# A change to a kernel

A Trainium2 kernel in Tile. Each change is traced through the code before it is run; then its result is given, and at the end why.

## The inputs

From the reference program:

~~~python
kernel_name = 'mk_prb_d2_jaxref_r8_13e44b'
~~~

The reference program's inputs, by name, type and shape:

~~~text
L0_attn_x: float32 [16, 256, 256]
L0_attn_w_qkv: float32 [256, 768]
L0_attn_w_out: float32 [256, 256]
L0_ffn_wq_gate: int32 [704, 256]
L0_ffn_s_gate: float32 [704]
L0_ffn_wq_up: int32 [704, 256]
L0_ffn_s_up: float32 [704]
L0_ffn_wq_down: int32 [256, 704]
L0_ffn_s_down: float32 [256]
L1_attn_Wq: float32 [16, 16, 16]
L1_attn_Wdkv: float32 [16, 64, 16]
L1_attn_Wuk: float32 [16, 64, 16]
L1_attn_Wuv: float32 [16, 64, 16]
L1_attn_ln_g: float32 [16, 64]
L1_attn_ln_b: float32 [16, 64]
L1_attn_Wo_h: float32 [16, 16, 16]
L1_attn_Wo: float32 [256, 256]
L1_attn_bo: float32 [256]
L1_ffn_gate_w: float32 [256, 32]
L1_ffn_wg: float32 [32, 256, 96]
L1_ffn_wu: float32 [32, 256, 96]
L1_ffn_wd: float32 [32, 96, 256]
L1_ffn_sg: float32 [256, 192]
L1_ffn_su: float32 [256, 192]
L1_ffn_sd: float32 [192, 256]
~~~

## The kernel

This version passes the check below. Parts that the changes do not touch are left out, as marked.

~~~python
from contextlib import ExitStack
import concourse.bass as bass
import concourse.tile as tile
from concourse import mybir
from concourse.bass import ds
from concourse.masks import make_identity
from concourse._compat import with_exitstack
F32 = mybir.dt.float32
F32R = mybir.dt.float32r
BF = mybir.dt.bfloat16
HP = mybir.dt.float16
I32 = mybir.dt.int32
# ... lines 13 to 15 left out
AX = mybir.AxisListType
PSUM = bass.MemoryType.PSUM
DRAM = bass.MemoryType.DRAM
P = 128
E = 256
H = 16
HID = 704
NEXP = 32
FE = 96
FS = 192
TOPK = 6
# ... lines 27 to 33 left out
ET = mybir.EngineType
# ... lines 35 to 37 left out
FIRST = 4
R0 = 3
TAIL = (0, 2, 0, 1, 0, 2, 0, 1, 2)
class Ctx:
    pass
def pause(n):
    for _ in range(n):
        yield
# ... lines 46 to 52 left out
def split_bf3(nc, pool, dst, src, tag, eng=None):
# ... lines 54 to 108 left out
        nc.gpsimd.iota(tmp, pattern=[[1, 16], [16, 8]], base=0, channel_multiplier=0)
    else:
        nc.gpsimd.iota(tmp, pattern=[[1, 128]], base=0, channel_multiplier=0)
    nc.vector.tensor_copy(natf, tmp)
    ps = psp.tile([P, 512], F32, tag="pj", name="mk_ps", bufs=7)
# ... lines 114 to 134 left out
def load_hl(nc, wp, tp, src, shape, name, parts=P):
# ... lines 136 to 151 left out
            ps = psp.tile([P, 512], F32, tag="pj", name="wq_ps", bufs=7)
# ... lines 153 to 162 left out
            ps = psp.tile([P, 512], F32, tag="pj", name="wq_ps", bufs=7)
# ... lines 164 to 191 left out
def usual(nc, tp, psp, w, flag):
# ... lines 193 to 201 left out
    ones = tp.tile([P, P], F32, name="us_ones")
# ... lines 203 to 211 left out
    ps = psp.tile([P, 512], F32, tag="pj", name="us_ps", bufs=7)
# ... lines 213 to 217 left out
    ps = psp.tile([P, 512], F32, tag="pj", name="us_ps2", bufs=7)
# ... lines 219 to 223 left out
def setup_l1(nc, wp, tp, psp, c, w):
    bm = tp.tile([P, 8], F32, name="bm")
    nc.vector.memset(bm, 1.0)
    nc.gpsimd.affine_select(out=bm, in_=bm, pattern=[[-16, 8]], compare_op=ALU.is_ge, fill=0.0, base=0, channel_multiplier=1)
    nc.gpsimd.affine_select(out=bm, in_=bm, pattern=[[16, 8]], compare_op=ALU.is_ge, fill=0.0, base=15, channel_multiplier=-1)
# ... lines 229 to 237 left out
    def rows(name):
# ... lines 239 to 267 left out
    ps = psp.tile([P, 512], F32, tag="pj", name="l1ps", bufs=7)
# ... lines 269 to 283 left out
        ps = psp.tile([P, 512], F32, tag="pj", name="l1ps", bufs=7)
# ... lines 285 to 288 left out
            ps = psp.tile([P, 512], F32, tag="pj", name="l1ps", bufs=7)
# ... lines 290 to 292 left out
            ps = psp.tile([P, 512], F32, tag="pj", name="l1ps", bufs=7)
# ... lines 294 to 296 left out
            ps = psp.tile([P, 512], F32, tag="pj", name="l1ps", bufs=7)
# ... lines 298 to 316 left out
        ps = psp.tile([P, 512], F32, tag="pj", name="l1ps", bufs=7)
# ... lines 318 to 320 left out
        ps = psp.tile([P, 512], F32, tag="pj", name="l1ps", bufs=7)
# ... lines 322 to 341 left out
class Attn:
# ... lines 343 to 345 left out
        self.sb, self.ps, self.pt, self.dr = pools
# ... lines 347 to 360 left out
            ps = self.ps.tile([P, 512], F32, tag="pj", name="S", bufs=7)
# ... lines 362 to 378 left out
        ps = self.ps.tile([P, 512], F32, tag="pj", name="mps", bufs=7)
# ... lines 380 to 392 left out
    def values(self, b, u):
# ... lines 394 to 400 left out
            ps = self.ps.tile([P, 512], F32, tag="pj", name="T", bufs=7)
# ... lines 402 to 436 left out
        if self.layer == 0:
            dst = ot.rearrange("p (j g f i) -> p g f j i", j=16, g=4, f=2)[:, hh]
# ... lines 439 to 441 left out
    def normalized(self, b):
        nc = self.nc
        ot = self.ot.pop(b)
        d = self.dr.tile([E, E], F32, tag="od", name="od")
        dn = self.dr.tile([H, E], F32, tag="dn", name="dn")
# ... lines 447 to 452 left out
        yield from pause(WAIT[0])
        den = self.sb.tile([P, 32], F32, tag="den", name="den")
        nc.sync.dma_start(den, dn.rearrange("j (a x) -> (j a) x", a=8))
        yield from pause(WAIT[1])
        nc.vector.reciprocal(den, den)
        yield from pause(WAIT[2])
        di = self.dr.tile([H, E], F32, tag="di", name="di")
# ... lines 460 to 462 left out
        yield from pause(WAIT[3])
        rd = self.sb.tile([P, 2, E], F32, tag="rdl", name="rdl")
        dv = di.rearrange("(c j) x -> c j x", c=2)
        for cc in range(2):
            nc.sync.dma_start(rd[:, cc], dv[cc].unsqueeze(1).to_broadcast([8, 16, E]))
        yield from pause(WAIT[4])
        nc.gpsimd.tensor_tensor(out=od, in0=od, in1=rd, op=ALU.mult)
# ... lines 470 to 473 left out
        yield from split_steps(nc, hi, lo, od, nc.gpsimd)
        self.od[b] = hi, lo
    def tokens(self, b, t):
        nc = self.nc
        ot = self.ot[b]
        ps = self.ps.tile([P, 512], F32, tag="pj", name="otp", bufs=7)
# ... lines 480 to 487 left out
        on = self.od[b][:, t].rearrange("p (h d) -> p h d", d=16)
        nc.vector.tensor_tensor(
            out=on.rearrange("p (c g) d -> p g c d", c=4), in0=pv[:, :, :, 0:16],
            in1=rec.unsqueeze(3).to_broadcast([P, 4, 4, 16]), op=ALU.mult,
        )
def weave(main, fill, lead=0):
    out, done = list(fill[:lead]), 0
    fill = fill[lead:]
    for n, u in enumerate(main):
        upto = len(fill) * n // len(main)
        out += fill[done:upto] + [u]
        done = upto
    return out + fill[done:]
class Line:
    def __init__(self, needs):
        self.open, self.begun, self.needs = {}, set(), needs
    def step(self):
        for key in [k for k, g in self.open.items() if next(g, self) is self]:
            del self.open[key]
    def run(self, units):
        for f, *a in units:
            name = f"{f.__name__}{f.__self__.layer}" if hasattr(f, "__self__") else f.__name__
            need = self.needs[name](*a) if name in self.needs else ()
            self.step()
            assert all(k in self.begun for k in need if k[1] >= 0), (name, a)
            while any(k in self.open for k in need):
                self.step()
            self.begun.add((name, *a))
            g = f(*a)
            if g is not None and next(g, self) is not self:
                self.open[(name, *a)] = g
    def finish(self, keep=()):
        while any(k[0] not in keep for k in self.open):
            self.step()
NEEDS = dict(
# ... lines 523 to 525 left out
    ffn_gu=lambda b, ch: [("prep_t", b)],
    raw_load=lambda b, n: [("qk", b, n)],
    v_load=lambda b: [("vproj", b), ("values0", b - 2, 7)],
    ffn_dn=lambda b: [("ffn_gu", b, 5), ("ffn_gu", b, 4)],
    maxrows0=lambda b: [("scores0", b, 7)],
    values0=lambda b, u: [("maxrows0", b)],
    normalized0=lambda b: [("values0", b, 7), ("normalized0", b - 1)],
    outproj=lambda b: [("normalized0", b), ("ffn_dn", b)],
    l1_ln=lambda b: [("outproj", b), ("ffn_dn", b), ("l1_xs", b - 1)],
# ... lines 535 to 540 stand in the diff
    sh_gu=lambda b, ch: [("l1_t", b), ("sh_dn", b - 1)],
    sh_dn=lambda b: [("sh_gu", b, 0), ("sh_gu", b, 1)],
    load=lambda b: [("l1_k", b), ("values1", b - 3, 7)],
    load_v=lambda b: [("l1_gv", b, 1), ("values1", b - 3, 7)],
    maxrows1=lambda b: [("scores1", b, 7)],
    values1=lambda b, u: [("maxrows1", b)],
    tokens1=lambda b, t: [("values1", b, 7)],
    norm_t=lambda b: [("tokens1", b, 0), ("tokens1", b, 1)],
    proj=lambda b: [("norm_t", b), ("sh_dn", b)],
)
def load_stacks(nc, q, k, qd, kd):
    for i in range(6):
        for t, d, term in ((q, qd, QT), (k, kd, KT)):
            nc.sync.dma_start(t[16 * i : 16 * i + 16], d[term[i]].rearrange("(j d) t -> d j t", d=16))
def body(tc, nc, c, w, g, general):
# ... lines 556 to 562 stand in the diff
    def pool(stack_, name, bufs=1, **kw):
        return stack_.enter_context(tc.tile_pool(name=name, bufs=bufs, reuse_waits="tile", **kw))
    ps = pool(ctx, "ps", space=PSUM)
    def pj(name):
        return ps.tile([P, 512], F32, tag="pj", name=name, bufs=7)
    wa = pool(ca, "wa")
# ... lines 569 to 572 left out
    for i in range(nst + 1):
        v = wa.tile([P, 2 * H, 32], F32, name=f"v{i}")
        nc.gpsimd.memset(v[:, :, 16:32], 1.0)
        vs.append(v)
# ... lines 577 to 579 left out
    at0 = Attn(nc, c, 0, lambda b: sets[b % nst][0], lambda b: sets[b % nst][1], lambda b: vs[b % nst], (sa, ps, pt, dr), 0.25, general)
    at1 = Attn(nc, c, 1, lambda b: sets1[b % len(sets1)][0], lambda b: sets1[b % len(sets1)][1], lambda b: vs1[b % len(sets1)], (sa, ps, pt, dr), 0.125)
    st = [dict() for _ in range(NB)]
# ... lines 583 to 585 left out
    def x_load(b):
        st[b]["xi"] = sb.tile([P, 2, E], F32, tag="xi", name="xi")
        nc.sync.dma_start(st[b]["xi"], xf[:, 2 * b : 2 * b + 2, :])
    def prep_ln(b):
        s = st[b]
        s["xn"] = sb.tile([P, 2, E], F32, tag="xn", name="xn")
        yield from layernorm(nc, sb, s["xn"], s["xi"], c, "a")
    def prep_t(b):
# ... lines 594 to 596 left out
        p_ = pj("tps")
        for k in range(2):
            for t in range(2):
                nc.tensor.transpose(p_[:, k * E + t * P : k * E + t * P + P], s["xn"][:, t, k * P : k * P + P], c.ident)
        yield
        yield from split_steps(nc, s["hi"], s["lo"], p_.rearrange("p (k x) -> p k x", k=2))
    def qk(b, n):
        s = st[b]
        d = dr.tile([3, E, E], BF, tag=f"qk{n}", name=f"qk{n}")
        s3 = sb.tile([P, 3, 2, E], BF, tag="s3", name="s3", bufs=2)
        pq = pj("pq")
# ... lines 608 to 613 left out
        yield from split_bf3(nc, sb, s3.rearrange("p t f x -> p t (f x)"), pq, "bf3")
        nc.sync.dma_start(d.rearrange("t (f p) x -> p t f x", p=P), s3)
        s[f"qk{n}"] = d
    def raw_load(b, n):
# ... lines 618 to 623 left out
    def vproj(b):
        s = st[b]
        v = sb.tile([P, 2, E], F32, tag="t2", name="vt", bufs=2)
        pv = pj("pv")
# ... lines 628 to 635 left out
        s["vd"] = dr.tile([E, E], F32, tag="vd", name="vd")
# ... lines 637 to 648 left out
    def gated(n, p_, ah, al, func_scale, up_scale):
        g = sb.tile([P, E], F32, tag="g", name="g", bufs=3)
        nc.scalar.activation(g[:n], p_[:n, 0:E], AF.Silu, scale=func_scale)
        yield
        if up_scale is None:
            nc.vector.tensor_tensor(out=g[:n], in0=p_[:n, E:512], in1=g[:n], op=ALU.mult)
# ... lines 655 to 658 left out
    def ffn_gu(b, ch):
# ... lines 660 to 676 left out
        py = pj("py")
# ... lines 678 to 689 left out
    def outproj(b):
        s = st[b]
        hi, lo = at0.od.pop(b)
        py = pj("pyo")
# ... lines 694 to 699 left out
    def l1_ln(b):
# ... lines 701 to 705 left out
    def l1_t(b):
# ... lines 707 to 710 left out
        p_ = pj("tps")
# ... lines 712 to 718 left out
    def l1_gate(b):
# ... lines 720 to 726 left out
    def l1_route(b):
# ... lines 728 to 732 left out
        sc = sb.tile([P, 2, NEXP], F32, tag="sc", name="sc")
        nc.vector.tensor_scalar(sc, pg[:, 0 : 2 * NEXP].rearrange("p (t e) -> p t e", t=2), 1.0, None, ALU.add)
        nc.vector.reciprocal(sc, sc)
        yield
        ti = sb.tile([P, 2, 8], U32, tag="ti", name="ti")
        sm = sb.tile([P, 2], F32, tag="sm", name="sm")
        tw = meta[:, 2 * b : 2 * b + 2, 8:16]
        for t in range(2):
            nc.vector.max(out=tw[:, t], in_=sc[:, t])
            nc.vector.max_index(out=ti[:, t], in_max=tw[:, t], in_values=sc[:, t])
        nc.vector.tensor_copy(meta[:, 2 * b : 2 * b + 2, 0:TOPK], ti[:, :, 0:TOPK])
        yield
        nc.vector.tensor_reduce(sm, tw[:, :, 0:TOPK], AX.X, ALU.add)
        nc.vector.tensor_scalar(sm, sm, 1e-20, None, ALU.add)
        nc.vector.reciprocal(sm, sm)
        nc.vector.tensor_tensor(out=tw, in0=tw, in1=sm.unsqueeze(2).to_broadcast([P, 2, 8]), op=ALU.mult)
        yield
        nc.sync.dma_start(xnd[b][:, :, E:ROW], meta[:, 2 * b : 2 * b + 2])
    def l1_gv(b, t):
        s = st[b]
        xn = s["xn1"]
        p_ = pj("pgv")
        tk = slice(t * P, t * P + P)
        for k in range(2):
            mm3(nc, p_[:, k * E : k * E + E], s["h1"][:, k, tk], s["l1"][:, k, tk], c.gv[0][:, k], c.gv[1][:, k], True, True)
        yield
        rs = sb.tile([P, H], F32, tag="rs1", name="rs1", bufs=2)
        pk = p_.rearrange("p (k u x) -> p k u x", k=2, u=2)
# ... lines 761 to 763 left out
        nc.vector.tensor_tensor(out=z, in0=pk[:, :, 0], in1=xn[:, t].rearrange("p (k x) -> p k x", k=2), op=ALU.mult)
        nc.vector.tensor_reduce(rs, z.rearrange("p k (h d) -> p (k h) d", d=16), AX.X, ALU.add)
        nc.vector.tensor_scalar(rs, rs, 1.0 / 64, EPS, ALU.mult, ALU.add)
        yield
        nc.gpsimd.tensor_tensor(out=rs, in0=rs, in1=c.mhalf[:, 0:H], op=ALU.pow)
        yield from pause(WPOW)
        xh = xn[:, t].rearrange("p (h d) -> p h d", d=16)
        nc.gpsimd.tensor_tensor(out=xh, in0=xh,
                                in1=rs.unsqueeze(2).to_broadcast([P, H, 16]), op=ALU.mult)
        nc.vector.tensor_tensor(out=v1, in0=v1, in1=rs.unsqueeze(2).to_broadcast([P, H, 16]), op=ALU.mult)
        yield
        nc.gpsimd.tensor_tensor(out=v1, in0=v1, in1=c.vb.rearrange("p (h d) -> p h d", d=16), op=ALU.add)
# ... lines 776 to 779 left out
    def l1_xs(b):
        s = st[b]
        s["sh"] = sa.tile([P, 2, E], F32R, tag="onh", name="xsh")
        s["sl"] = sa.tile([P, 2, E], F32R, tag="onl", name="xsl")
        p_ = pj("tps")
        for k in range(2):
            for t in range(2):
                nc.tensor.transpose(p_[:, k * E + t * P : k * E + t * P + P], s["xn1"][:, t, k * P : k * P + P], c.ident)
        yield
        yield from split_steps(nc, s["sh"], s["sl"], p_.rearrange("p (k x) -> p k x", k=2))
    def l1_k(b):
        s = st[b]
        k3 = sb.tile([P, 3, 2, E], BF, tag="s3", name="k3", bufs=2)
        kf = sb.tile([P, 2, E], F32, tag="t2", name="kf", bufs=2)
        p_ = pj("pk1")
        for k in range(2):
            mm3(nc, p_[:, k * E : k * E + E], c.mk[0][:, k], c.mk[1][:, k], s["sh"][:, k], s["sl"][:, k], True, True)
        yield
        for k in range(2):
            nc.scalar.activation(kf[:, k], p_[:, k * E : k * E + E], AF.Identity, bias=c.ab[:, k : k + 1])
        yield from split_bf3(nc, sb, k3.rearrange("p t f x -> p t (f x)"), kf.rearrange("p k x -> p (k x)"), "bf3", nc.gpsimd)
        nc.sync.dma_start(kd1[b].rearrange("t (f p) x -> p t f x", p=P), k3)
    def sh_gu(b, ch):
# ... lines 803 to 806 left out
        p_ = pj("psh")
        cols = slice(ch * FE, ch * FE + FE)
        for i in range(2):
            for k in range(2):
                mm3(nc, p_[:FE, i * E : i * E + E], c.sgu[0][:, i, k, cols], c.sgu[1][:, i, k, cols], s["h1"][:, k], s["l1"][:, k], k == 0, k == 1)
        yield
        yield from gated(FE, p_, s["sah"][:, ch], s["sal"][:, ch], 1.0, None)
    def sh_dn(b):
        s = st[b]
        p_ = pj("psd")
        for t in range(2):
            for ch in range(2):
                tk = slice(t * P, t * P + P)
                mm3(nc, p_[:, t * E : t * E + E], s["sah"][:, ch, tk], s["sal"][:, ch, tk], c.sdn[0][:, ch], c.sdn[1][:, ch], ch == 0, ch == 1)
        yield
        nc.vector.tensor_tensor(out=s["x"], in0=s["x"], in1=p_.rearrange("p (t x) -> p t x", t=2), op=ALU.add)
        yield
        nc.gpsimd.tensor_tensor(out=s["x"], in0=s["x"], in1=c.bo.unsqueeze(1).to_broadcast([P, 2, E]), op=ALU.add)
        yield
# ... lines 826 to 939 stand in the diff
            bounds_check=bound, oob_is_err=False,
        )
        if group in groups:
            tc.declare_no_dep(ins.ins, group=group, reason="every slot is written once")
        groups.setdefault(group, []).append(ins.ins)
        tc.add_to_no_dep_group(group, ins.ins)
    def after_all(ins, group, first):
        if first is None:
            for g in groups[group]:
                tc.add_manual_dep(ins, g.name, mybir.DependencyInfo(mybir.DependencyClass.Sync, mybir.DependencyReason.DATA), reason="scattered rows")
        else:
            tc.add_manual_dep(ins, first.name, mybir.DependencyInfo(mybir.DependencyClass.NoSync, mybir.DependencyReason.DATA), reason="scattered rows")
        return first or ins
    def rows(b):
        xr = s2.tile([P, 2, ROW], F32, tag="xrow", name="xrow", bufs=3)
        nc.sync.dma_start(xr, xnd[b])
        for t in range(2):
            yield
# ... lines 958 to 965 stand in the diff
    def load_v(b):
        nc.sync.dma_start(vs1[b % len(sets1)], vd1[b])
    def norm_t(b):
        p_ = pj("tps")
        on = at1.od.pop(b)
        for t in range(2):
            for k in range(2):
                nc.tensor.transpose(p_[:, k * E + t * P : k * E + t * P + P], on[:, t, k * P : k * P + P], c.ident)
# ... lines 974 to 976 left out
        yield from split_steps(nc, hi, lo, p_.rearrange("p (k x) -> p k x", k=2))
        on_[b] = hi, lo
    def proj(b):
# ... lines 980 to 982 left out
        py = pj("pyo")
# ... lines 984 to 988 left out
        nc.vector.tensor_tensor(out=xt, in0=xt, in1=py.rearrange("p (t x) -> p t x", t=2), op=ALU.add)
        yield
        nc.sync.dma_start(x2d[b], xt)
    def weights(e):
        for e2 in range(e, min(e + 2, NEXP)):
            nc.sync.dma_start(gul[:, e2, :, 0:FE].bitcast(F32), w["wg"][e2].rearrange("(k p) f -> p k f", p=P))
            nc.sync.dma_start(gul[:, e2, :, FE : 2 * FE].bitcast(F32), w["wu"][e2].rearrange("(k p) f -> p k f", p=P))
        nc.sync.dma_start(dnl[:, e : e + 2].bitcast(F32), w["wd"][e : e + 2].rearrange("e f n -> f e n"))
    def units(*lists):
        return [u for u in lists if 0 <= u[1] < NB]
    line = Line(dict(
        NEEDS,
        load=lambda b: NEEDS["load"](b) + ([("values0", NB - 1 - (NB - 1 - b) % 2, 7)] if b < 2 else [("reorder", NB - 1, 3)]),
        load_v=lambda b: NEEDS["load_v"](b) + ([("values0", NB - 1 - (NB - 1 - b) % 2, 7)] if b < 2 else [("l1_gv", NB - 1, 1)]),
    ))
    with ExitStack() as cs:
        tp = pool(cs, "setup", side="right")
# ... lines 1006 to 1011 left out
    sb = pool(cl, "sb")
    def ticks(i):
        main = []
        for u in range(8):
            main += units((at1.scores, i, u), (at1.values, i - 1 - (u < 2), (u + 6) % 8), *([(load, i + 1)] if u == 3 else []), *([(load_v, i)] if u == 4 else []))
        fill = units((at1.tokens, i - 2, 0), (at1.tokens, i - 2, 1), (norm_t, i - 2), (proj, i - 2))
        return main, fill, units((at1.maxrows, i))
    if general:
        for b in range(NB):
# ... lines 1021 to 1027 stand in the diff
                line.finish()
        first = 0
    else:
        order.enter_context(tc.manual_schedule(engines={ET.PE, ET.Activation, ET.DVE, ET.Pool, ET.SP}))
        early = {(NB, 1): [(load, 0)], (NB + 1, 1): [(at1.maxrows, 0), (load, 1)]}
        early[NB + 1, 0] = [u for u in ticks(0)[0] if u[0] is not load]
        for i in range(1, FIRST):
            main, fill, end = ticks(i)
            us = weave(main, fill) + end
            half = len(us) // 2
            early[NB + 1 + i, 0], early[NB + 1 + i, 1] = us[:half], us[half:]
        for i in range(-2, NB + 5):
            mains = [
                units(*((at0.scores, i - 1, u) for u in range(8))),
# ... lines 1042 to 1048 stand in the diff
            ]
            for half, (main, fill) in enumerate(zip(mains, fills)):
                line.run(weave(main + early.get((i, half), []), fill))
        line.finish(("scores1", "maxrows1", "values1", "tokens1", "norm_t", "proj"))
        order.close()
        order.enter_context(tc.manual_schedule(engines={ET.PE, ET.Activation, ET.DVE, ET.Pool}))
        first = FIRST
    cl.close()
# ... lines 1057 to 1072 stand in the diff
        for b in range(NB):
            for f, *a in ((load,), (load_v,), *((at1.scores, u) for u in range(8)), (at1.maxrows,), *((at1.values, u) for u in range(8)), (at1.tokens, 0), (at1.tokens, 1),
                          (norm_t,), (proj,)):
                line.run([(f, b, *a)])
                line.finish()
# ... lines 1078 to 1091 stand in the diff
    order.close()
    ca.close()
    ce = ExitStack()
    order.enter_context(tc.manual_schedule(engines={ET.PE} if general else {ET.PE, ET.Activation, ET.DVE}))
    wh = pool(ce, "w3")
    s3 = pool(ce, "s3", 2)
    guh = wh.tile([P, NEXP, 2, 2 * FE], F32R, name="guh")
    dnh = wh.tile([FE, NEXP, E], F32R, name="dnh")
    def split_w(e):
        for hi, lo in ((guh[:, e], gul[:, e]), (dnh[:, e], dnl[:, e])):
            nc.scalar.copy(hi, lo.bitcast(F32))
            nc.vector.tensor_tensor(out=lo, in0=lo.bitcast(F32), in1=hi.bitcast(F32), op=ALU.subtract)
    mt = {}
    G = 4
    def fetch(i):
# ... lines 1107 to 1109 left out
        ins = nc.sync.dma_start(xg, xs_d[i * P : (i + G) * P, :].rearrange("(g p) e -> p g e", p=P)).ins
        mt["first"] = after_all(ins, "x", mt.get("first"))
        _, er = nc.values_load_multi_w_load_instructions(
            te_row[0:1, i : i + G], engines=[ET.PE], min_val=0, max_val=min(i + G - 1, NEXP - 1),
            skip_runtime_bounds_check_because="the tile's expert is clamped on chip, and no tile comes before its expert's number",
        )
        d6 = s3.tile([P, G, TOPK], F32, tag="d6", name="d6")
        d1 = s3.tile([P, G], F32, tag="d1", name="d1")
        di = s3.tile([P, G], I32, tag="di", name="di", bufs=6)
        eq = s3.tile([P, G, TOPK], F32, tag="eq", name="eq")
        nc.vector.tensor_tensor(out=eq, in0=xg[:, :, E : E + TOPK], in1=te_bc[:, i : i + G].unsqueeze(2).to_broadcast([P, G, TOPK]), op=ALU.is_equal)
        nc.vector.tensor_tensor(out=d6, in0=eq, in1=rk.unsqueeze(1).to_broadcast([P, G, TOPK]), op=ALU.mult)
        nc.vector.tensor_reduce(d1, d6, AX.X, ALU.add)
        nc.vector.tensor_tensor(out=di, in0=d1, in1=xg[:, :, E + TOPK], op=ALU.add)
        wt = s3.tile([P, G], F32, tag="wt", name="wt", bufs=6)
        nc.vector.tensor_tensor(out=d6, in0=eq, in1=xg[:, :, E + 8 : E + 8 + TOPK], op=ALU.mult)
        nc.vector.tensor_reduce(wt, d6, AX.X, ALU.add)
        for g in range(G):
            mt[i + g] = dict(x=xg[:, g], er=er[g], di=di[:, g : g + 1], w=wt[:, g : g + 1])
    def transpose_x(i):
        s = mt[i]
        p_ = pj("tp")
        for k in range(2):
            nc.tensor.transpose(p_[:, k * P : k * P + P], s["x"][:, k * P : k * P + P], c.ident)
        s["hi"] = s3.tile([P, 2, P], F32R, tag="mh", name="mh")
        s["lo"] = s3.tile([P, 2, P], F32R, tag="ml", name="ml")
        split_hl(nc, s["hi"], s["lo"], p_[:, 0:E].rearrange("p (k t) -> p k t", k=2))
    def gate_up(i):
        s = mt[i]
        pg = pj("pg")
        for k in range(2):
            mm3(nc, pg[:, 0 : 2 * FE], s["hi"][:, k], s["lo"][:, k], guh[:, ds(s["er"], 1), k, :], gul[:, ds(s["er"], 1), k, :], k == 0, k == 1)
        s["a"] = s3.tile([P, FE], F32, tag="a", name="a")
        nc.scalar.activation(s["a"], pg[:, 0:FE], AF.Silu)
        nc.vector.tensor_tensor(out=s["a"], in0=pg[:, FE : 2 * FE], in1=s["a"], op=ALU.mult)
# ... lines 1145 to 1151 left out
    def down(i):
        s = mt.pop(i)
        py = pj("py")
        mm3(nc, py[:, 0:E], s["ah"], s["al"], dnh[:, ds(s["er"], 1), :], dnl[:, ds(s["er"], 1), :], True, True)
        y = s3.tile([P, E], F32, tag="my", name="my", bufs=6)
        nc.scalar.activation(y, py[:, 0:E], AF.Copy, scale=s["w"])
        scatter(y, s["di"], y_d, TOPK * T - 1, "y")
    for i in range(-8, NTL + 2):
        if 0 <= i + 6 < NEXP:
            split_w(i + 6)
        for f, j in ((fetch, i + 8), (transpose_x, i + 2), (gate_up, i + 1), (transpose_a, i), (down, i - 1)):
# ... lines 1163 to 1168 stand in the diff
    for b in range(NB):
        xt = s4.tile([P, 2, E], F32, tag="xt", name="xt")
        nc.sync.dma_start(xt, x2d[b])
        for t in range(2):
# ... lines 1173 to 1179 stand in the diff
                for r in range(TOPK + 1):
                    nc.tensor.matmul(p_[:, 0:E], lhsT=c.ident, rhs=yt[:, r] if r < TOPK else xt[:, t], start=r == 0, stop=r == TOPK)
                nc.scalar.copy(xt[:, t], p_[:, 0:E])
            else:
                eng = (nc.vector, nc.gpsimd)[who]
# ... lines 1185 to 1190 stand in the diff
    ctx: ExitStack, tc: tile.TileContext,
    x, w_qkv, w_out, wq_gate, s_gate, wq_up, s_up, wq_down, s_down,
    Wq, Wdkv, Wuk, Wuv, ln_g, ln_b, Wo_h, Wo, bo,
    gate_w, wg, wu, wd, sg, su, sd, out, dbg=None,
):
    nc = tc.nc
    w = dict(w_qkv=w_qkv, w_out=w_out, wq_gate=wq_gate, s_gate=s_gate, wq_up=wq_up, s_up=s_up, wq_down=wq_down,
             s_down=s_down, Wq=Wq, Wdkv=Wdkv, Wuk=Wuk, Wuv=Wuv, ln_g=ln_g, ln_b=ln_b, Wo_h=Wo_h, Wo=Wo, bo=bo,
             gate_w=gate_w, wg=wg, wu=wu, wd=wd, sg=sg, su=su, sd=sd)
    g = Ctx()
    NB = g.NB = x.shape[0]
    NT = g.NT = NB * 2
    NTL = g.NTL = NT * TOPK + NEXP
    T = g.T = NT * P
    g.xf = x.rearrange("b s e -> (b s) e").rearrange("(t p) e -> p t e", p=P)
    g.of = out.rearrange("b s e -> (b s) e").rearrange("(t p) e -> p t e", p=P)
    c = Ctx()
    cp = ctx.enter_context(tc.tile_pool(name="const", bufs=1))
    g.dr = ctx.enter_context(tc.tile_pool(name="dram", bufs=2, space=DRAM))
    dk = ctx.enter_context(tc.tile_pool(name="dkeep", bufs=1, space=DRAM))
    g.x1d, g.x2d = ([dk.tile([P, 2, E], F32, name=f"{n}{b}") for b in range(NB)] for n in ("x1d", "x2d"))
    g.xnd = [dk.tile([P, 2, ROW], F32, name=f"xnd{b}") for b in range(NB)]
    g.vd1 = [dk.tile([P, 2, H, 32], F32, name=f"vd1_{b}") for b in range(NB)]
    g.qd1, g.kd1 = ([dk.tile([3, E, E], BF, name=f"{n}{b}") for b in range(NB)] for n in ("qd1_", "kd1_"))
    g.xs_d = dk.tile([NTL * P, ROW], F32, name="xs_d")
    g.y_d = dk.tile([TOPK * T, E], F32, name="y_d")
# ... lines 1217 to 1224 stand in the diff
    with ExitStack() as cs:
        psp = cs.enter_context(tc.tile_pool(name="ps0", bufs=2, space=PSUM))
        tp = cs.enter_context(tc.tile_pool(name="setup0", bufs=1))
        consts(nc, cp, psp, c)
        usual(nc, tp, psp, w, flag)
        masks(nc, cp, tp, psp, c)
        tokid = tp.tile([P, NT], I32, name="tokid")
# ... lines 1232 to 1237 stand in the diff
    with branch.Else():
        body(tc, nc, c, w, g, True)
_INS = ['L0_attn_x', 'L0_attn_w_qkv', 'L0_attn_w_out', 'L0_ffn_wq_gate', 'L0_ffn_s_gate', 'L0_ffn_wq_up', 'L0_ffn_s_up',
        'L0_ffn_wq_down', 'L0_ffn_s_down', 'L1_attn_Wq', 'L1_attn_Wdkv', 'L1_attn_Wuk', 'L1_attn_Wuv', 'L1_attn_ln_g',
        'L1_attn_ln_b', 'L1_attn_Wo_h', 'L1_attn_Wo', 'L1_attn_bo', 'L1_ffn_gate_w', 'L1_ffn_wg', 'L1_ffn_wu', 'L1_ffn_wd',
        'L1_ffn_sg', 'L1_ffn_su', 'L1_ffn_sd']
_OUTS = [((16, 256, 256), 'float32')]
def kernel(**inputs):
# ... lines 1246 to 1248 left out
    from concourse import mybir as _mybir
    from concourse.bass_utils import run_bass_kernel_spmd as _run
    nc = _bacc.Bacc("TRN2", target_bir_lowering=False, num_devices=1)
    arrays, args = {}, []
    for name in _INS:
        a = _np.ascontiguousarray(inputs[name])
        arrays[f"in_{name}_dram"] = a
        args.append(nc.dram_tensor(f"in_{name}_dram", a.shape, _mybir.dt.from_np(a.dtype), kind="ExternalInput").ap())
    for i, (shape, dtype) in enumerate(_OUTS):
        dt = _mybir.dt.from_np(_np.dtype(dtype))
        args.append(nc.dram_tensor(f"out_{i}_dram", shape, dt, kind="ExternalOutput").ap())
# ... lines 1260 to 1264 left out
~~~

## The check

Each version is built for the chip and then run in the instruction-level simulator with its race detector on. The run must end, and the outputs must be finite and agree with the reference within bounds. A version can fail by a data race, a semaphore race, a deadlock, NaN or inf, wrong values, a read of memory that it has not written, or a refusal by the build. The simulator fills memory that was never written with NaN and refuses most reads of bytes that still belong to an earlier tile. Tile gives a tile its slot at its first write; tiles of one tag take their slots in the order in which the code first writes them, while other ready work may be reordered; a deadlock over slots is found when the kernel is built.

## Change 1, to the kernel above

~~~diff
--- before.py
+++ after.py
@@ -535,6 +535,8 @@
     l1_t=lambda b: [("l1_ln", b), ("sh_gu", b - 1, 1), ("l1_gate", b - 1)],
     l1_gate=lambda b: [("l1_t", b)],
     l1_route=lambda b: [("l1_gate", b)],
+    count=lambda b: [("l1_route", b)],
+    rows=lambda b: [("place", b)],
     l1_gv=lambda b, t: [("l1_t", b), ("l1_gv", b - 1, 1), ("l1_xs", b - 1)],
     l1_xs=lambda b: [("l1_gv", b, 0), ("l1_gv", b, 1)],
     l1_k=lambda b: [("l1_xs", b)],
@@ -556,7 +558,7 @@
     NB, NT, NTL, T = g.NB, g.NT, g.NTL, g.T
     xf, of, dr = g.xf, g.of, g.dr
     x1d, x2d, xnd, vd1, qd1, kd1, xs_d, y_d = g.x1d, g.x2d, g.xnd, g.vd1, g.qd1, g.kd1, g.xs_d, g.y_d
-    meta, slots, pads, te_row, te_bc, rk = g.meta, g.slots, g.pads, g.te_row, g.te_bc, g.rk
+    meta, slots, pads, rk = g.meta, g.slots, g.pads, g.rk
     NX = 2 if general else 5
     nst = 1 if general else 2
     ctx, ca, cl, order = ExitStack(), ExitStack(), ExitStack(), ExitStack()
@@ -826,114 +828,93 @@
         yield
         nc.sync.dma_start(x1d[b], s["x"])
         st[b] = None
-    used = [0]
-    def room(shape, dtype=F32):
-        n = 1
-        for x_ in shape:
-            n *= x_
-        words = n // 2 if dtype == BF else n
-        t_ = space[:, used[0] : used[0] + words].bitcast(dtype)
-        used[0] += words
-        if len(shape) == 2:
-            t_ = t_.rearrange("p (a b) -> p a b", a=shape[0])
-        elif len(shape) == 3:
-            t_ = t_.rearrange("p (a b c) -> p a b c", a=shape[0], b=shape[1])
-        return t_
-    def route_units(psp):
-        r = Ctx()
-        def iota(n, step, base, mult):
-            ti = room([n], I32)
-            nc.gpsimd.iota(ti, pattern=[[step, n]], base=base, channel_multiplier=mult)
-            tf = room([n])
-            nc.vector.tensor_copy(tf, ti)
-            return tf
-        def constants():
-            r.ie = iota(NEXP, 1, 0, 0)
-            r.pcol = iota(1, 1, 0, 1)
-            r.tau = iota((NTL + P - 1) // P, P, 0, 1)
-            ti = room([TOPK], I32)
-            nc.gpsimd.iota(ti, pattern=[[1, TOPK]], base=0, channel_multiplier=0)
-            nc.vector.tensor_scalar(rk, ti, float(T), None, ALU.mult)
-            r.before, r.ones = room([P], BF), room([P], BF)
-            nc.vector.memset(r.ones, 1.0)
-            nc.gpsimd.affine_select(out=r.before, in_=r.ones, pattern=[[1, P]], compare_op=ALU.is_ge, fill=0.0, base=-1, channel_multiplier=-1)
-            r.t6 = room([NT, TOPK])
-            nc.vector.tensor_copy(r.t6, meta[:, :, 0:TOPK])
-            r.oh = room([NT, TOPK, NEXP], BF)
-            r.mf, r.sl, r.tot = room([NT, NEXP]), room([NT, NEXP]), room([NT, NEXP])
-            r.mb = room([NT, NEXP], BF)
-            r.run = room([NT + 1, NEXP])
-            r.pick = [room([NT, NEXP]) for _ in range(2)]
-            r.sf = room([NT, TOPK])
-        def onehot(k):
-            nc.vector.tensor_tensor(
-                out=r.oh[:, :, k], in0=r.t6[:, :, k : k + 1].to_broadcast([P, NT, NEXP]),
-                in1=r.ie.unsqueeze(1).to_broadcast([P, NT, NEXP]), op=ALU.is_equal,
-            )
-        def members():
-            nc.vector.tensor_reduce(r.mf, r.oh.rearrange("p t r e -> p t e r"), AX.X, ALU.add)
-            nc.vector.tensor_copy(r.mb, r.mf)
-        def counts():
-            mb, sl, tot = (x_.rearrange("p t e -> p (t e)") for x_ in (r.mb, r.sl, r.tot))
-            for a in range(0, NT * NEXP, 512):
-                n = min(512, NT * NEXP - a)
-                for lhs, dst in ((r.before, sl), (r.ones, tot)):
-                    p_ = psp()
-                    nc.tensor.matmul(p_[:, :n], lhsT=lhs, rhs=mb[:, a : a + n], start=True, stop=True)
-                    nc.vector.tensor_copy(dst[:, a : a + n], p_[:, :n])
-            nc.vector.memset(r.run[:, 0], 0.0)
-            for t in range(NT):
-                nc.vector.tensor_tensor(out=r.run[:, t + 1], in0=r.run[:, t], in1=r.tot[:, t], op=ALU.add)
-        def bases():
-            cnt = r.cnt = r.run[:, NT]
-            ni = room([NEXP], I32)
-            r.ntl, r.incl, r.one32, r.base = (room([NEXP]) for _ in range(4))
-            nc.vector.tensor_scalar(ni, cnt, 127.0, None, ALU.add)
-            nc.vector.tensor_single_scalar(ni, ni, 7, op=ALU.arith_shift_right)
-            nc.vector.tensor_copy(r.ntl, ni)
-            nc.vector.tensor_scalar(r.ntl, r.ntl, 1.0, None, ALU.max)
-            nc.vector.memset(r.one32, 1.0)
-            nc.vector.tensor_tensor_scan(out=r.incl, data0=r.one32, data1=r.ntl, initial=0.0, op0=ALU.mult, op1=ALU.add)
-            nc.vector.tensor_tensor(out=r.base, in0=r.incl, in1=r.ntl, op=ALU.subtract)
-            nc.vector.tensor_scalar(r.base, r.base, 128.0, None, ALU.mult)
-            nc.vector.tensor_tensor(out=r.sl, in0=r.sl, in1=r.run[:, 0:NT], op=ALU.add)
-            nc.vector.tensor_tensor(out=r.sl, in0=r.sl, in1=r.base.unsqueeze(1).to_broadcast([P, NT, NEXP]), op=ALU.add)
-        def picks(k):
-            nc.vector.tensor_tensor(out=r.pick[k % 2], in0=r.oh[:, :, k], in1=r.sl, op=ALU.mult)
-            nc.vector.tensor_reduce(r.sf[:, :, k], r.pick[k % 2], AX.X, ALU.add)
-            if k == TOPK - 1:
-                nc.vector.tensor_copy(slots, r.sf.rearrange("p t r -> p (t r)"))
-        def padding():
-            npad, rest, rinc, end, tl, hd, g = (room([NEXP]) for _ in range(7))
-            nc.vector.scalar_tensor_tensor(out=npad, in0=r.ntl, scalar=128.0, in1=r.cnt, op0=ALU.mult, op1=ALU.subtract)
-            nc.vector.tensor_scalar(rest, npad, -1.0, 128.0, ALU.mult, ALU.add)
-            nc.vector.tensor_tensor_scan(out=rinc, data0=r.one32, data1=rest, initial=0.0, op0=ALU.mult, op1=ALU.add)
-            nc.vector.tensor_tensor(out=rinc, in0=rinc, in1=rest, op=ALU.subtract)
-            nc.vector.tensor_scalar(end, r.incl[:, NEXP - 1 : NEXP].to_broadcast([P, NEXP]), 128.0, None, ALU.mult)
-            nc.vector.tensor_tensor(out=tl, in0=rinc, in1=npad, op=ALU.subtract)
-            nc.vector.tensor_tensor(out=tl, in0=tl, in1=end, op=ALU.add)
-            nc.vector.tensor_tensor(out=hd, in0=r.base, in1=r.cnt, op=ALU.add)
-            nc.vector.tensor_scalar(g, npad, r.pcol, None, ALU.is_gt)
-            nc.vector.tensor_tensor(out=hd, in0=hd, in1=tl, op=ALU.subtract)
-            nc.vector.tensor_tensor(out=hd, in0=hd, in1=g, op=ALU.mult)
-            nc.vector.tensor_tensor(out=hd, in0=hd, in1=tl, op=ALU.add)
-            nc.vector.tensor_scalar(pads, hd, r.pcol, None, ALU.add)
-        def experts():
-            ntc = (NTL + P - 1) // P
-            te, tei, g = room([ntc]), room([ntc], I32), room([NEXP])
-            for k in range(ntc):
-                nc.vector.tensor_scalar(g, r.incl, r.tau[:, k : k + 1], 0.0, ALU.is_le, ALU.add, accum_out=te[:, k : k + 1])
-            nc.vector.tensor_scalar(te, te, float(NEXP - 1), None, ALU.min)
-            nc.vector.tensor_copy(tei, te)
-            te_f = dr.tile([ntc, P], F32, tag="te_f", name="te_f")
-            te_i = dr.tile([ntc, P], I32, tag="te_i", name="te_i")
-            for k in range(ntc):
-                nc.sync.dma_start(te_f[k].rearrange("(p o) -> p o", o=1), te[:, k : k + 1])
-                nc.sync.dma_start(te_i[k].rearrange("(p o) -> p o", o=1), tei[:, k : k + 1])
-            nc.sync.dma_start(te_row, te_i.rearrange("k p -> (k p)")[0:NTL].rearrange("(o n) -> o n", o=1))
-            nc.sync.dma_start(te_bc, te_f.rearrange("k p -> (k p)")[0:NTL].rearrange("(o n) -> o n", o=1).broadcast_to([P, NTL]))
-        return [lambda f=f, a=a: f(*a) for f, *a in (
-            (constants,), *((onehot, k) for k in range(TOPK)), (members,), (counts,), (bases,), *((picks, k) for k in range(TOPK)), (padding,), (experts,))]
+    def onehot(b, pool_, tag, **kw):
+        oh = pool_.tile([P, E], F32, tag=tag, name="oh", **kw).bitcast(BF)[:, 0 : 2 * TOPK * NEXP]
+        oh = oh.rearrange("p (t r e) -> p t r e", t=2, r=TOPK)
+        nc.vector.tensor_tensor(
+            out=oh, in0=meta[:, 2 * b : 2 * b + 2, 0:TOPK].unsqueeze(3).to_broadcast([P, 2, TOPK, NEXP]),
+            in1=g.ie.unsqueeze(1).unsqueeze(1).to_broadcast([P, 2, TOPK, NEXP]), op=ALU.is_equal,
+        )
+        return oh
+    def count(b):
+        oh = onehot(b, sb, "g", bufs=3)
+        yield
+        m = sb.tile([P, NEXP], BF, tag="members", name="members")
+        with nc.allow_low_precision(reason="counts of up to 12 are exact"):
+            nc.vector.tensor_reduce(m, oh.rearrange("p t r e -> p e (t r)"), AX.X, ALU.add)
+        nc.vector.tensor_tensor(out=g.count, in0=g.count, in1=m, op=ALU.add)
+    def bases():
+        r = g.r = Ctx()
+        for name in ("ntl", "incl", "one32", "base", "cnt"):
+            setattr(r, name, s2.tile([P, NEXP], F32, name="r_" + name))
+        p_ = pj("cps")
+        nc.tensor.matmul(p_[:, 0:NEXP], lhsT=g.ones, rhs=g.count, start=True, stop=True)
+        nc.vector.tensor_copy(r.cnt, p_[:, 0:NEXP])
+        ni = s2.tile([P, NEXP], I32, name="r_ni")
+        nc.vector.tensor_scalar(ni, r.cnt, 127.0, None, ALU.add)
+        nc.vector.tensor_single_scalar(ni, ni, 7, op=ALU.arith_shift_right)
+        nc.vector.tensor_copy(r.ntl, ni)
+        nc.vector.tensor_scalar(r.ntl, r.ntl, 1.0, None, ALU.max)
+        nc.vector.memset(r.one32, 1.0)
+        nc.vector.tensor_tensor_scan(out=r.incl, data0=r.one32, data1=r.ntl, initial=0.0, op0=ALU.mult, op1=ALU.add)
+        nc.vector.tensor_tensor(out=r.base, in0=r.incl, in1=r.ntl, op=ALU.subtract)
+        nc.vector.tensor_scalar(r.base, r.base, 128.0, None, ALU.mult)
+        nc.vector.memset(g.count, 0.0)
+    def place(b):
+        oh = onehot(b, s2, "oh", bufs=2)
+        m = s2.tile([P, 2, NEXP], BF, tag="members", name="members", bufs=2)
+        with nc.allow_low_precision(reason="counts of up to 6 are exact"):
+            nc.vector.tensor_reduce(m, oh.rearrange("p t r e -> p t e r"), AX.X, ALU.add)
+        p_ = pj("place")
+        for t in range(2):
+            a = p_[:, t * NEXP : (t + 1) * NEXP]
+            nc.tensor.matmul(a, lhsT=g.before, rhs=m[:, t], start=True, stop=False)
+            if t:
+                nc.tensor.matmul(a, lhsT=g.ones, rhs=m[:, 0], start=False, stop=False)
+            nc.tensor.matmul(a, lhsT=g.ones, rhs=g.count, start=False, stop=True)
+        yield
+        sl = s2.tile([P, 2, NEXP], F32, tag="sl", name="sl")
+        nc.vector.tensor_tensor(out=sl, in0=p_[:, 0 : 2 * NEXP].rearrange("p (t e) -> p t e", t=2),
+                                in1=g.r.base.unsqueeze(1).to_broadcast([P, 2, NEXP]), op=ALU.add)
+        for t in range(2):
+            nc.vector.tensor_tensor(out=g.count, in0=g.count, in1=m[:, t], op=ALU.add)
+        pick = s2.tile([P, 2, TOPK, NEXP], F32, tag="pick", name="pick")
+        nc.vector.tensor_tensor(out=pick, in0=oh, in1=sl.unsqueeze(2).to_broadcast([P, 2, TOPK, NEXP]), op=ALU.mult)
+        sf = s2.tile([P, 2, TOPK], F32, tag="sf", name="sf")
+        nc.vector.tensor_reduce(sf, pick, AX.X, ALU.add)
+        nc.vector.tensor_copy(slots[:, 2 * b * TOPK : (2 * b + 2) * TOPK], sf.rearrange("p t r -> p (t r)"))
+    def padding():
+        r = g.r
+        npad, rest, rinc, end, tl, hd, x_ = (s2.tile([P, NEXP], F32, name=f"r_p{i}") for i in range(7))
+        nc.vector.scalar_tensor_tensor(out=npad, in0=r.ntl, scalar=128.0, in1=r.cnt, op0=ALU.mult, op1=ALU.subtract)
+        nc.vector.tensor_scalar(rest, npad, -1.0, 128.0, ALU.mult, ALU.add)
+        nc.vector.tensor_tensor_scan(out=rinc, data0=r.one32, data1=rest, initial=0.0, op0=ALU.mult, op1=ALU.add)
+        nc.vector.tensor_tensor(out=rinc, in0=rinc, in1=rest, op=ALU.subtract)
+        nc.vector.tensor_scalar(end, r.incl[:, NEXP - 1 : NEXP].to_broadcast([P, NEXP]), 128.0, None, ALU.mult)
+        nc.vector.tensor_tensor(out=tl, in0=rinc, in1=npad, op=ALU.subtract)
+        nc.vector.tensor_tensor(out=tl, in0=tl, in1=end, op=ALU.add)
+        nc.vector.tensor_tensor(out=hd, in0=r.base, in1=r.cnt, op=ALU.add)
+        nc.vector.tensor_scalar(x_, npad, g.pcol, None, ALU.is_gt)
+        nc.vector.tensor_tensor(out=hd, in0=hd, in1=tl, op=ALU.subtract)
+        nc.vector.tensor_tensor(out=hd, in0=hd, in1=x_, op=ALU.mult)
+        nc.vector.tensor_tensor(out=hd, in0=hd, in1=tl, op=ALU.add)
+        nc.vector.tensor_scalar(pads, hd, g.pcol, None, ALU.add)
+    def experts():
+        ntc = (NTL + P - 1) // P
+        te, tei, x_ = s2.tile([P, ntc], F32, name="r_te"), s2.tile([P, ntc], I32, name="r_tei"), s2.tile([P, NEXP], F32, name="r_x")
+        for k in range(ntc):
+            nc.vector.tensor_scalar(x_, g.r.incl, g.tau[:, k : k + 1], 0.0, ALU.is_le, ALU.add, accum_out=te[:, k : k + 1])
+        nc.vector.tensor_scalar(te, te, float(NEXP - 1), None, ALU.min)
+        nc.vector.tensor_copy(tei, te)
+        yield
+        te_f = dr.tile([ntc, P], F32, tag="te_f", name="te_f")
+        te_i = dr.tile([ntc, P], I32, tag="te_i", name="te_i")
+        for k in range(ntc):
+            nc.sync.dma_start(te_f[k].rearrange("(p o) -> p o", o=1), te[:, k : k + 1])
+            nc.sync.dma_start(te_i[k].rearrange("(p o) -> p o", o=1), tei[:, k : k + 1])
+        yield from pause(8)
+        nc.sync.dma_start(te_row, te_i.rearrange("k p -> (k p)")[0:NTL].rearrange("(o n) -> o n", o=1))
+        nc.sync.dma_start(te_bc, te_f.rearrange("k p -> (k p)")[0:NTL].rearrange("(o n) -> o n", o=1).broadcast_to([P, NTL]))
     def scatter(src, idx, dst, bound, group):
         ins = nc.gpsimd.indirect_dma_start(
             out=dst, out_offset=bass.IndirectOffsetOnAxis(ap=idx, axis=0), in_=src, in_offset=None,
@@ -958,8 +939,8 @@
             for r in range(TOPK):
                 n = (2 * b + t) * TOPK + r
                 scatter(xr[:, t], slots[:, n : n + 1], xs_d, NTL * P - 1, "x")
-        for e in range(2 * b, 2 * b + 2):
-            for z in range(e, NEXP, NB * 2):
+        for e in range(2 * b - 2, 2 * b + 2 if b == NB - 1 else 2 * b):
+            for z in range(max(e, 0), NEXP if e >= 0 else 0, NB * 2):
                 scatter(xz, pads[:, z : z + 1], xs_d, NTL * P - 1, "x")
     def load(b):
         load_stacks(nc, *sets1[b % len(sets1)], qd1[b], kd1[b])
@@ -1021,7 +1002,7 @@
             for f, *a in (
                 (x_load,), (prep_ln,), (prep_t,), (qk, 0), (qk, 1), (vproj,), (raw_load, 0), (raw_load, 1), *((reorder, h) for h in range(4)), (v_load,),
                 *((ffn_gu, ch) for ch in range(6)), (ffn_dn,), *((at0.scores, u) for u in range(8)), (at0.maxrows,), *((at0.values, u) for u in range(8)),
-                (at0.normalized,), (outproj,), (l1_ln,), (l1_t,), (l1_gate,), (l1_gv, 0), (l1_gv, 1), (l1_route,), (l1_xs,), (l1_k,),
+                (at0.normalized,), (outproj,), (l1_ln,), (l1_t,), (l1_gate,), (l1_gv, 0), (l1_gv, 1), (l1_route,), (count,), (l1_xs,), (l1_k,),
                 (sh_gu, 0), (sh_gu, 1), (sh_dn,),
             ):
                 line.run([(f, b, *a)])
@@ -1042,7 +1023,7 @@
                 units(*(x for u in range(8) for x in ((at0.values, i - 2, u), *([(reorder, i, u // 2)] if u % 2 else [])))),
             ]
             fills = [
-                units((at0.normalized, i - 3), (x_load, i + 2), (raw_load, i, 0), (sh_gu, i - 5, 0), (ffn_gu, i, 0), (sh_gu, i - 5, 1), (ffn_gu, i, 1), (raw_load, i, 1),
+                units((at0.normalized, i - 3), (x_load, i + 2), (raw_load, i, 0), (sh_gu, i - 5, 0), (ffn_gu, i, 0), (sh_gu, i - 5, 1), (ffn_gu, i, 1), (count, i - 5), (raw_load, i, 1),
                       (ffn_gu, i, 2), (l1_t, i - 4), (ffn_gu, i, 3), (v_load, i - 1), (ffn_gu, i, 4), (l1_gv, i - 4, 0), (ffn_gu, i, 5), (l1_gv, i - 4, 1)),
                 units((at0.maxrows, i - 1), (prep_t, i + 1), (sh_dn, i - 5), (l1_gate, i - 4), (qk, i + 1, 0), (l1_route, i - 4), (qk, i + 1, 1), (outproj, i - 3),
                       (l1_xs, i - 4), (vproj, i + 1), (ffn_dn, i), (prep_ln, i + 2), (l1_k, i - 4), (l1_ln, i - 3)),
@@ -1057,16 +1038,17 @@
     wr = pool(ctx, "w3r", side="right")
     gul = wr.tile([P, NEXP, 2, 2 * FE], F32R, name="gul")
     dnl = wr.tile([FE, NEXP, E], F32R, name="dnl")
-    space = gul.rearrange("p e k f -> p (e k f)")
+    te_row = wr.tile([1, NTL], I32, name="te_row")
+    te_bc = wr.tile([P, NTL], F32, name="te_bc")
     s2 = pool(ca, "s2")
     xz = s2.tile([P, ROW], F32, name="xz")
     nc.gpsimd.memset(xz, 0.0)
     nc.gpsimd.memset(xz[:, E : E + TOPK], -1.0)
     nc.gpsimd.memset(xz[:, E + TOPK : E + TOPK + 1], 1048576.0)
-    route = [(f,) for f in route_units(lambda: pj("cps"))]
-    more = [(rows, b) for b in range(NB)], [(weights, e) for e in range(0, NEXP, 2)]
+    more = [[(bases,)] + [(place, b) for b in range(2)] + [x_ for b in range(NB) for x_ in units((rows, b), (place, b + 2))]]
+    more[0][4:4] = [(padding,), (experts,)]
+    more.append([(weights, e) for e in range(0, NEXP, 2)])
     if general:
-        line.run(route)
         for us in more:
             line.run(us)
         line.finish()
@@ -1078,14 +1060,10 @@
     else:
         for i in range(first, NB + 3):
             main, fill, end = ticks(i)
-            if i < first + R0:
-                n = (len(route) + first + R0 - i - 1) // (first + R0 - i)
-                fill, route = fill + route[:n], route[n:]
-            else:
-                left = max(1, NB - i)
-                for us in more:
-                    n = (len(us) + left - 1) // left
-                    fill, us[:n] = fill + us[:n], []
+            left = max(1, NB - i)
+            for us in more:
+                n = (len(us) + left - 1) // left
+                fill, us[:n] = fill + us[:n], []
             n = 4 if i < NB else 2
             line.run(main[:n] + weave(main[n:], fill) + end)
         line.finish()
@@ -1163,6 +1141,7 @@
             if 0 <= j < NTL:
                 f(j)
     order.close()
+    order.enter_context(tc.manual_schedule(engines={ET.PE, ET.Activation, ET.DVE, ET.Pool, ET.SP}))
     ce.close()
     s4 = pool(ctx, "s4", 3)
     after = None
@@ -1173,7 +1152,7 @@
             yt = s4.tile([P, TOPK, E], F32, tag="yt", name="yt", bufs=6)
             r0 = (2 * b + t) * P
             ins = nc.sync.dma_start(yt, y_d.rearrange("(r t) e -> t r e", r=TOPK)[r0 : r0 + P]).ins
-            after = after_all(ins, "y", after)
+            after = after or after_all(ins, "y", None)
             who = TAIL[(2 * b + t) % len(TAIL)]
             if who == 2:
                 p_ = pj("sum")
@@ -1185,6 +1164,7 @@
                 for r in range(TOPK):
                     eng.tensor_tensor(out=xt[:, t], in0=xt[:, t], in1=yt[:, r], op=ALU.add)
         nc.sync.dma_start(of[:, 2 * b : 2 * b + 2], xt)
+    order.close()
     ctx.close()
 @with_exitstack
 def kernel_body(
@@ -1217,8 +1197,6 @@
     g.meta = cp.tile([P, NT, 16], F32, name="meta")
     g.slots = cp.tile([P, NT * TOPK], I32, name="slots")
     g.pads = cp.tile([P, NEXP], I32, name="pads")
-    g.te_row = cp.tile([1, NTL], I32, name="te_row")
-    g.te_bc = cp.tile([P, NTL], F32, name="te_bc")
     g.rk = cp.tile([P, TOPK], F32, name="rk")
     flag = cp.tile([1, 1], I32, name="flag")
     c.w2 = [cp.tile([P, 2, E], F32R, name=f"w2_{i}") for i in range(2)]
@@ -1232,6 +1210,20 @@
         nc.gpsimd.iota(tokid, pattern=[[P, NT]], base=0, channel_multiplier=1)
         nc.gpsimd.memset(g.meta[:, :, TOPK + 1], 0.0)
         nc.gpsimd.tensor_copy(g.meta[:, :, TOPK], tokid)
+        def iota(name, n, step, base, mult):
+            ti, tf = tp.tile([P, n], I32, name=name + "_i"), cp.tile([P, n], F32, name=name)
+            nc.gpsimd.iota(ti, pattern=[[step, n]], base=base, channel_multiplier=mult)
+            nc.gpsimd.tensor_copy(tf, ti)
+            return tf
+        g.ie, g.pcol, g.tau = iota("ie", NEXP, 1, 0, 0), iota("pcol", 1, 1, 0, 1), iota("tau", (NTL + P - 1) // P, P, 0, 1)
+        g.before, g.ones = (cp.tile([P, P], BF, name=n) for n in ("before", "ones"))
+        nc.gpsimd.memset(g.ones, 1.0)
+        nc.gpsimd.affine_select(out=g.before, in_=g.ones, pattern=[[1, P]], compare_op=ALU.is_ge, fill=0.0, base=-1, channel_multiplier=-1)
+        ti = tp.tile([P, TOPK], I32, name="rki")
+        nc.gpsimd.iota(ti, pattern=[[1, TOPK]], base=0, channel_multiplier=0)
+        nc.gpsimd.tensor_scalar(g.rk, ti, float(T), None, ALU.mult)
+        g.count = cp.tile([P, NEXP], BF, name="count")
+        nc.gpsimd.memset(g.count, 0.0)
     short = nc.values_load(flag[0:1, 0:1], min_val=0, max_val=1, skip_runtime_bounds_check_because="a comparison's result")
     with tc.If(short != 0) as branch:
         body(tc, nc, c, w, g, False)
~~~

### Trace

1. Hunks in order.
 - `NEEDS`: new keys `count` and `rows`.
 - Unpacking: `te_row`, `te_bc` no longer come from `g`.
 - Routing: `room` and `route_units`, which lived inside `gul`, go. In come `onehot` (tag "g" of `sb`, bufs 3, or tag "oh" of `s2`, bufs 2), `count`, `bases`, `place`, `padding`, `experts`, with one "pj" bank in `bases` and one in each `place`.
 - `rows`: padding scatters shift by one batch.
 - Fill lists: `count` is placed in the general list and in `fills`.
 - `te_row`, `te_bc` move to `wr`; `more` is rebuilt; the R0 phase goes.
 - Tail: manual order on five engines; `after` is set once.
 - Setup: `ie`, `pcol`, `tau`, `before`, `ones`, `rk`, `count` are built on Pool.

2. Who writes each new name first? `g.ie`, `g.pcol`, `g.tau`, `g.before`, `g.ones`, `g.rk`, `g.count` are written in `kernel_body` before either `body` call. `affine_select` writes all of `g.before`, filling 0 where column - partition - 1 < 0, so column m sums partitions k < m: an exclusive prefix. `te_row` and `te_bc` are body locals, assigned before any call of `experts`. `g` inside `count` and `place` is body's parameter; the other `g`s are local to `gated`, `after_all` and `fetch`. Whether `consts` already uses a name such as "ones" in `cp` is left out.

3. Does `count(b)` run for every batch, after its routing? `l1_route` is at `i - 4` in half 1, so batch b routes at i = b+4. `count` is at `i - 5` in half 0, at i = b+5. The loop ends at i = NB+4 = 20, which runs count(15). For b = 0: route at i = 4, count at i = 5. `count=lambda b: [("l1_route", b)]` is begun by then and is drained if still open. `line.finish(...)` does not list "count" in keep, so all 16 finish before `bases` is emitted. The order closes.

4. Can tag "g" run out, with bufs=3? `gated` writes `g` with ACT, yields, then multiplies; lines 655 to 658 are left out, as is `split_steps`. Suppose `ffn_gu`'s hidden body yields once before `gated`, as `sh_gu` prints, and a tile lives four ticks: activation, multiply, high part, low part. A middle trip has 8 main units and 16 fills: u0, f0, f1, u1, f2, f3, ... `sh_gu 0` starts at tick 5 (g live 6-9), `ffn_gu 0` at 7 (8-11), `sh_gu 1` at 8 (9-12), `ffn_gu 1` at 10 (11-14), `count` at 11 (oh 11-12). At tick 11 `self.step()` first emits the last read of `ffn_gu 0`'s tile, then `ffn_gu 1`'s activation, and only then does `f(*a)` emit `oh`. Three tiles are then live, and the slot awaited belongs to a reader emitted earlier. It closes on that lifetime; a lifetime longer by a tick would give four. On the last trip, i = 20, only `sh_gu 0`, `sh_gu 1` and `count` remain, so three.

5. Legality of `onehot`. The tile is [128, 256] F32, 1024 bytes; as BF it has 512 elements, and `0 : 2 * TOPK * NEXP` is 384. The output is (2, 6, 32); `meta` steps (16, 1, 0) and `ie` (0, 0, 1): three free dimensions each. `"p t r e -> p e (t r)"` merges because t steps 192 = 6·32. Both BF reductions sit in `nc.allow_low_precision`, so the low-precision check is covered. No yield falls inside either context.

6. Is BF exact? A token's six experts are distinct, so one partition gains at most 2 per batch, 32 over 16 batches. `g.count` is therefore exact. `nc.tensor.matmul(p_[:, 0:NEXP], lhsT=g.ones, rhs=g.count, start=True, stop=True)` sums 128 such rows in fp32: at most 4096. `tensor_reduce(sf, pick, ...)` sums one nonzero slot number below 28672 in F32. All exact.

7. The two groups in `place`'s bank. For t = 0: `before` with start, then `ones`·`count` with stop. For t = 1: start at columns 32-63, two further adds. The Trainium skill says that a `first_mm` matmul clears written-bits over the whole bank but not the data. Group 0 needs no more adds when group 1 starts, and its data stays. The t = 1 sum is the prefix within its tile, plus all of tile 0, plus earlier batches: right.

8. Is `g.count` current in `place(1)`? `place(0)` yields once after its matmuls. When `place(1)` is reached, `run` calls `self.step()` first, which emits the two additions to `g.count` and ends the generator. Only then is `f(*a)` evaluated. The same holds for every following pair. `bases` ends with `nc.vector.memset(g.count, 0.0)` after its matmul has read the counts; Tile orders that write after the read. Reset and running prefix agree.

9. Order in `more[0]`. It is bases, place 0, place 1, rows 0, place 2, rows 1, ..., and the insertion at index 4 gives bases, place 0, place 1, rows 0, padding, experts, place 2, ... `rows(b)` needs `place(b)`; place 1 precedes rows 1, place 15 precedes rows 15. Length 1+2+2+16+14 = 35. At i = 4, `left` is 12 and n = 3; at i = 15 and beyond `left` is 1, so nothing remains over. `padding` is not a generator and is emitted whole, before rows 1.

10. Do padding scatters read unwritten `pads`, or miss some? For b = 0, e is -2 and -1, and `NEXP if e >= 0 else 0` makes both ranges empty. For b = 1, e is 0, 1; for b = 8, e is 14, 15; for b = 15, e is 28 to 31. With step 32, each of the 32 columns is scattered once, after `padding`. The formula for `pads` is unchanged, so the slots remain disjoint.

11. Does `weights` collide with routing data? `space` is gone, so nothing else uses `gul`; loading it from i = 4 is free of aliasing. `experts` writes `te_i` by DMA and reads it by DMA; these are Tile-tracked DRAM tiles, and the Trainium skill says only the completion semaphore orders such DMAs, which Tile emits. `pause(8)` is not needed for correctness.

12. The tail: `after = after or after_all(ins, "y", None)`. Only the first `yt` load gets edges to all y scatters, and later loads lose their edge to it. Can they pass it? The new `manual_schedule` includes `ET.SP`, so SP issues in code order. The first load's waits are met on SP before any later load is issued, and DMA engines themselves do not wait (the Trainium skill puts a DMA's semaphore wait on the issuing sequencer). So every load follows all scatters. The output store stands before the next batch's loads on SP, which costs time only: no later instruction feeds an earlier one. `order.close()` precedes `ctx.close()`.

13. Space. `s2` grows by roughly 6 KiB (oh 2048, pick 1536, about 20 tiles of 128 bytes or less, members, sl, sf). `wr` gains 1792 bytes and `cp` sheds about 1 KiB. The other tenants are left out, so no total can be formed. PSUM stays on the "pj" tag; `place` holds one bank across one tick, read by DVE on the next step.

14. Weighing. No printed line gives a fault. The riskiest new access is `count`'s `oh` in tag "g", closed by `self.step()` emitting the older tile's last read first, on the hidden lifetime of step 4; the unseen space total is next. The tail's dropped edges close on SP code order. The forecast is a pass, with the residual risk in slots or space.

Verdict before the run: it passes the check (chance of passing: 73 in 100).

### Result

The version passed the check.

## Why change 1 passed

A near version deadlocked:

~~~text
DeadlockException: Deadlock detected!
Tile io_260 (needed by I-262, InstIota from kernel.py::1215) is waiting for a slot of tag 'io' (without tag= or offset=, a tile's tag is its name) of pool 'setup0' (bufs=1); all of that tag's slots are held by io_256.
Tile iof_257 (needed by I-259, InstTensorCopy from kernel.py::1216) is waiting for a slot of tag 'iof' (without tag= or offset=, a tile's tag is its name) of pool 'const' (bufs=1); all of that tag's slots are held by iof_253.
If the tiles on a line above must be live at the same time, raise bufs= for their tag or give some of them another tag.
  line 1252, in kernel: with _tile.TileContext(nc) as tc:
~~~

From that version to this one:

~~~diff
--- before.py
+++ after.py
@@ -1211,10 +1211,10 @@
         nc.gpsimd.memset(g.meta[:, :, TOPK + 1], 0.0)
         nc.gpsimd.tensor_copy(g.meta[:, :, TOPK], tokid)
-        def iota(n, step, base, mult):
-            ti, tf = tp.tile([P, n], I32, name="io"), cp.tile([P, n], F32, name="iof")
+        def iota(name, n, step, base, mult):
+            ti, tf = tp.tile([P, n], I32, name=name + "_i"), cp.tile([P, n], F32, name=name)
             nc.gpsimd.iota(ti, pattern=[[step, n]], base=base, channel_multiplier=mult)
             nc.gpsimd.tensor_copy(tf, ti)
             return tf
-        g.ie, g.pcol, g.tau = iota(NEXP, 1, 0, 0), iota(1, 1, 0, 1), iota((NTL + P - 1) // P, P, 0, 1)
+        g.ie, g.pcol, g.tau = iota("ie", NEXP, 1, 0, 0), iota("pcol", 1, 1, 0, 1), iota("tau", (NTL + P - 1) // P, P, 0, 1)
         g.before, g.ones = (cp.tile([P, P], BF, name=n) for n in ("before", "ones"))
         nc.gpsimd.memset(g.ones, 1.0)
~~~

The easiest place to break was the setup helper that makes the three index tables. It is called three times, and its float results `g.ie`, `g.pcol` and `g.tau` must all be live together, since `onehot`, `padding` and `experts` read them inside `body`, long after setup. Pool `const` has bufs=1, and the message states the rule: without `tag=` or `offset=`, a tile's tag is its name.

The line that keeps this right is `tp.tile([P, n], I32, name=name + "_i"), cp.tile([P, n], F32, name=name)`. The calls pass "ie", "pcol" and "tau", so each table has its own tag and slot.

The near version named every tile "io" and "iof". `iof_253`, most likely `g.ie`, held the one slot of tag "iof" until its readers in the body. `iof_257`, needed by the tensor copy I-259, therefore waited for it. `io_256`, the copy's likely input, stayed held, so `io_260` for the next iota I-262 waited too. The "io" wait looks like a consequence: a scratch tile is free after its copy, so it would only have serialized. Tile found this while building, so there was no program.

On a chip. No chip run of this version is shown, and a pass in the simulator leaves that open.

The trace in hindsight. The forecast was right. Step 2 traced the new tables to their writers, yet never tested whether three calls of one helper get separate slots; step 14 called `oh` the riskiest access instead.

Step 4: "8 main units and 16 fills" is false; the printed first fill list has 17, `count` being the eighth. The quoted ticks come out the same. Step 13: "about 20 tiles of 128 bytes or less" is false; `bases`, `padding` and `experts` make 6, 7 and 3, which is 16. Its roughly 6 KiB still holds.

Step 4's lifetime of `g`, step 2's doubt over names in `consts` and step 13's space total rested on left-out lines. The pass shows only that none of the three broke this build in the simulator; it gives neither the lifetime nor the total.

To carry over. When a helper allocating tiles from a bufs=1 pool is called several times and its results stay live together, check that each call gives its tile a distinct name or tag, or that `bufs=` is raised for their shared tag; a writer for every name is not enough.
